# A change to a kernel

A Trainium2 kernel in raw Bass. Each change is traced through the code before it is run; then its result is given, and at the end why.

## The inputs

From the reference program:

~~~python
kernel_name = 'mk_conv_seq_d1_conv_nchw512_ab5a8a'
~~~

The reference program's inputs, by name, type and shape:

~~~text
x: float32 [8, 512, 52, 52]
L0_conv_w_off1: float32 [3, 512, 1, 1]
L0_conv_b_off1: float32 [3]
L0_conv_w1: float32 [256, 512, 1, 1]
L0_conv_b1: float32 [256]
L0_conv_g1: float32 [256]
L0_conv_bb1: float32 [256]
L0_conv_m1: float32 [256]
L0_conv_v1: float32 [256]
L0_conv_w_off2: float32 [27, 256, 3, 3]
L0_conv_b_off2: float32 [27]
L0_conv_w2: float32 [512, 256, 3, 3]
L0_conv_b2: float32 [512]
L0_conv_g2: float32 [512]
L0_conv_bb2: float32 [512]
L0_conv_m2: float32 [512]
L0_conv_v2: float32 [512]
~~~

## The kernel

This version passes the check below. Parts that the changes do not touch are left out, as marked.

~~~python
from contextlib import ExitStack
import numpy as np
import concourse.bass as bass
from concourse import mybir
N_IMAGES, C_OUT, HEIGHT, WIDTH = 8, 512, 52, 52
C_MID = C_OUT // 2
IMAGE = HEIGHT * WIDTH
P = 128
PIXELS = N_IMAGES * IMAGE
TILES = PIXELS // P
CHUNK = 13
CHUNKS = TILES // CHUNK
CHUNK_PX = CHUNK * P
TAPS = 9
PLAN = 5 * TAPS
GROUP_TILES = 4
BLOCK_PX = GROUP_TILES * P
SUPER_TILES = (GROUP_TILES,) * (TILES // GROUP_TILES - 1) + (3, 2)
FIRST_TILE = tuple(sum(SUPER_TILES[:s]) for s in range(len(SUPER_TILES)))
# ... lines 20 to 23 left out
GATHERS = 18
VALS = 3
TABLE_ROWS = PIXELS + WIDTH
EPS, SLOPE = 1e-5, 0.1
# ... lines 28 to 35 stand in the diff
TURNS = ((0, 3), (3, 4), (7, 3), (10, 3))
DY = 32
SLOTS = 8
def pixel_constants():
    g = np.arange(PIXELS)
    y, x, first = g % IMAGE // WIDTH, g % WIDTH, g // IMAGE * IMAGE + WIDTH
# ... lines 42 to 54 stand in the diff
    ALU, ACT, AX = mybir.AluOpType, mybir.ActivationFunctionType, mybir.AxisListType
    ds = bass.ds
    table1 = nc.dram_tensor("table1", [TABLE_ROWS, 2 * C_MID], f32, kind="Internal").ap()
    table2 = nc.dram_tensor("table2", [TABLE_ROWS, 2 * C_MID], f32, kind="Internal").ap()
    plan2 = nc.dram_tensor("plan2", [P, TILES + 1, PLAN], f32, kind="Internal").ap()
    KT1 = C_OUT // P
    KT2 = C_MID // P
    N1 = C_MID + 4
    N_OFF = 3 * TAPS
    SLABS = TAPS * KT2
    NORMS = 5
    with ExitStack() as ctx:
        def sb(name, shape, dt=f32):
            return ctx.enter_context(nc.sbuf_tensor(name, shape, dt))
        def sem(name):
            return ctx.enter_context(nc.semaphore(name))
        early = ctx.enter_context(ExitStack())
        def early_sb(name, shape, dt=f32):
            return early.enter_context(nc.sbuf_tensor(name, shape, dt))
# ... lines 74 to 76 left out
        val_lo = sb("val_lo", [P, VALS, KT2, BLOCK_PX], f32r)
        norm2_cols = sb("norm2_cols", [P, NORMS, KT1])
        bias2 = sb("bias2", [P, KT1])
# ... lines 80 to 87 stand in the diff
        h_stage = area_a[:, 0:CHUNK * C_MID].rearrange("p (t c) -> p t c", t=CHUNK)
        h_t = area_a[:, CHUNK * C_MID:CHUNK * C_MID + KT2 * CHUNK_PX].rearrange("p (k n) -> p k n", k=KT2)
        Q_SIZE = P + CHUNK_PX + WIDTH
        area_b = early_sb("area_b", [P, SLOTS * 4 * C_MID + Q_SIZE])
        HALF_SLABS = SLABS // 2
        w2_raw = area_b[:, 0:HALF_SLABS * C_OUT].rearrange("p (s n) -> p s n", s=HALF_SLABS)
        at = HALF_SLABS * C_OUT
# ... lines 95 to 107 stand in the diff
            nonlocal at
            at += n
            assert at <= C_SIZE, at
            return area_c[:, at - n:at]
        woff_sb = part(KT2 * TAPS * DY).rearrange("p (k x n) -> p k x n", k=KT2, x=3)
        weights1 = part(4 * TILES).rearrange("p (q t) -> p q t", q=4)
# ... lines 114 to 186 stand in the diff
                count[0] += 1
                ins.then_inc(done, 1)
                dve.wait_ge(done, count[0])
            return link, count
        def table_writes(eng, table, source, c, half, written):
            j, n = HALVES[half]
            for row, col in ((WIDTH, 0), (0, C_MID)):
                dst = table[ds(c * CHUNK_PX + row + j * P, n * P), col:col + C_MID]
                eng.dma_start(dst.rearrange("(t p) c -> p t c", p=P), source[:, j:j + n, 0:C_MID])\
                    .then_inc(written, 16)
        with ExitStack() as phase:
            def sem(name):
                return phase.enter_context(nc.semaphore(name))
# ... lines 200 to 210 left out
            table_written = [sem("table_written_a"), sem("table_written_b")]
# ... lines 212 to 216 left out
            w2_split = sem("w2_split")
            om_ready = sem("om_ready")
            gate_ready = sem("gate_ready")
# ... lines 220 to 226 stand in the diff
                      for j in range(CHUNK)]
            MOST_BACK = max(X_BACK)
            def x_tile(j):
# ... lines 230 to 234 left out
            def _(sp):
                sp.dma_start(w1_sb, w1.rearrange("(k p) n -> p k n", p=P)).then_inc(first_loaded, 16)
                sp.dma_start(norm1_sb, norm1.unsqueeze(0).to_broadcast([P, NORMS, C_MID]))\
                    .then_inc(first_loaded, 16)
                for c in range(CHUNKS):
                    for quarter, (j, n) in enumerate(QUARTERS):
                        if c:
                            sp.wait_ge(x_split, CHUNK * (c - 1) + j + n)
# ... lines 243 to 246 left out
                        if c == 0 and quarter == 0:
                            for dst, src in (
                                (norm2_sb, norm2.unsqueeze(0).to_broadcast([P, NORMS, C_OUT])),
# ... lines 250 to 256 stand in the diff
                                sp.dma_start(dst, src).then_inc(const_loaded, 16)
                            for k in range(KT2):
# ... lines 259 to 262 left out
            def _(pool):
                nc.gpsimd.memset(offsets1_flat[:, 0:C_MID], 0.0).then_inc(edge_cleared, 1)
# ... lines 265 to 277 left out
            def _(pe):
                pe.sem_inc(x_used, MOST_BACK)
# ... lines 280 to 292 left out
            def _(act):
                def root(norm, nth):
                    act.wait_ge(var_ready, nth)
# ... lines 296 to 303 left out
                def copy_y(c, j):
                    for half, (j0, n) in enumerate(HALVES):
                        if j == j0:
                            act.wait_ge(table_written[half], (c + 1) * 32)
                    act.wait_ge(x_used, c * CHUNK + j + 1 + MOST_BACK)
                    nc.scalar.activation(y_stage[:, j, :], y_bank(j)[:, 0:C_MID], ACT.Copy)
                    nc.scalar.activation(offsets1[:, ds(c * CHUNK + j, 1), :],
                                         y_bank(j)[:, C_MID:C_MID + 3].unsqueeze(1), ACT.Copy).then_inc(y_copied, 1)
                    for half, (j0, n) in enumerate(HALVES):
                        if j == j0 + n - 1:
                            act.wait_ge(y_copied, c * CHUNK + 6 + j0 + n)
                            table_writes(act, table1, y_stage, c, half, table_written[half])
# ... lines 316 to 322 stand in the diff
                        upper(c, j)
                        if j >= 2:
# ... lines 325 to 333 left out
                act.sem_inc(y_copied, 6)
                for half in range(2):
                    act.sem_inc(table_written[half], 32)
# ... lines 337 to 347 left out
            def _(dve):
# ... lines 349 to 393 left out
                def plan(nth):
                    tile0, n = PLANS[nth]
                    dve.wait_ge(y_copied, tile0 + n + 6)
                    steps = [0]
                    def link_in_plan(ins):
# ... lines 399 to 405 stand in the diff
                def chunk(c, first=False, last=False, slabs=()):
                    slabs = list(slabs)
# ... lines 408 to 422 left out
                chunk(CHUNKS - 1, last=True)
                plan(1)
# ... lines 425 to 435 stand in the diff
            convolved = sem("convolved")
# ... lines 437 to 480 stand in the diff
                    if t >= SLOTS:
# ... lines 482 to 647 stand in the diff
        gather2 = sb("gather2", [P, GATHERS, 4 * C_MID])
        val = sb("val", [P, VALS, GROUP_TILES, C_MID])
# ... lines 650 to 652 left out
        with ExitStack() as phase:
            def sem(name):
                return phase.enter_context(nc.semaphore(name))
# ... lines 656 to 658 left out
            gathered = [sem(f"gathered2_{s}") for s in range(GATHERS)]
            near_scaled = sem("near_scaled")
            lines_ready = sem("lines_ready")
            line_scaled = sem("line_scaled")
            sampled = sem("sampled3")
# ... lines 664 to 814 left out
                def add_far(it, r, i):
                    dve.wait_ge(near_scaled, units_to(it, r, i))
                    near = gather2[:, slot(r, i), 0:2 * C_MID]
                    nc.vector.scalar_tensor_tensor(out=near, in0=gather2[:, slot(r, i), 2 * C_MID:4 * C_MID],
                                                   scalar=weight(r, i, 1), in1=near,
                                                   op0=ALU.mult, op1=ALU.add).then_inc(lines_ready, 1)
# ... lines 821 to 862 left out
            def _(pe):
                def transpose(it, r):
                    pe.wait_ge(sampled, units_to(it, r, tiles_of(r) - 1))
                    if exists(it, r - 2):
                        pe.wait_ge(lo_ready, taps_to(it, r - 2))
                    for i in range(tiles_of(r)):
                        for kt in range(KT2):
                            last = nc.tensor.transpose(psum_val[:, r % 2, kt, i * P:(i + 1) * P],
                                                       val[:, r % VALS, i, kt * P:(kt + 1) * P], ident[:, :])
                    last.then_inc(transposed, 1)
                def multiply(it, r):
                    n, k = tiles_of(r) * P, r % TAPS
                    pe.wait_ge(lo_ready, taps_to(it, r))
                    for oc in range(KT1):
                        if k == 0 and exists(it, r - 1):
                            pe.wait_ge(evacuated, (super_of(it, r) - 1) * KT1 + oc + 1)
                        for kt in range(KT2):
                            w = k * KT2 + kt
                            for a, b in ((w2_hi, val_hi), (w2_hi, val_lo), (w2_lo, val_hi)):
                                last = nc.tensor.matmul(
# ... lines 883 to 885 left out
                        last.then_inc(multiplied, 1)
                def step(it, r):
                    if exists(it, r):
                        transpose(it, r)
# ... lines 890 to 902 stand in the diff
        "norm1": np.stack([a[n] for n in ("g1", "v1", "m1", "bb1", "b1")]),
        "w_off2": np.pad(a["w_off2"].transpose(3, 1, 2, 0), ((0, 0), (0, 0), (0, 0), (0, DY - 3 * TAPS)))
# ... lines 905 to 907 left out
        "norm2_col": np.stack([a[n] for n in ("g2", "v2", "m2", "bb2", "b2")])
        .reshape(5, C_OUT // P, P).transpose(2, 0, 1),
# ... lines 910 to 916 stand in the diff
    nc = bacc.Bacc("TRN2", target_bir_lowering=False, num_devices=1)
    args = [nc.dram_tensor(k, v.shape, mybir.dt.from_np(v.dtype), kind="ExternalInput").ap()
# ... lines 919 to 923 left out
~~~

## The check

Each version is built for the chip and then run in the instruction-level simulator with its race detector on. The run must end, and the outputs must be finite and agree with the reference within bounds. A version can fail by a data race, a semaphore race, a deadlock, NaN or inf, wrong values, a read of memory that it has not written, or a refusal by the build. The simulator fills memory that was never written with NaN and refuses most reads of bytes that still belong to an earlier tile. The race detector takes semaphore waits and drains, with what follows from them, as order. Queue order serves between TensorE's matmuls and transposes, except in the row-tile case below; on another engine it does not order a compute instruction's write after an earlier compute instruction's read, whatever the distance. It also counts as data races, when nothing orders them, two engines on one PSUM bank and 32-partition quadrant, reads included; two matmuls from different row tiles of one tiling mode into one bank and quadrant; and two Pool instructions in which different Q7 cores both read or both write the same 16 partitions, the cores being counted from each operand's start partition. A wait on an engine's compute instruction covers its earlier compute instructions. Most reads of SBUF or PSUM bytes last written under another tensor's name are refused, padding included.

## Change 1, to the kernel above

~~~diff
--- before.py
+++ after.py
@@ -28,8 +28,6 @@
 ROUND = 1.5 * 2.0**23
 HALVES = ((0, 6), (6, 7))
 QUARTERS = ((0, 3), (3, 3), (6, 3), (9, 4))
-BLOCKS = ((0, 3), (3, 3), (6, 3), (9, 2), (11, 2))
-CHUNK_ROWS = CHUNK_PX // WIDTH
 BAND_ROWS = 8
 BAND = BAND_ROWS * WIDTH
 BANDS = ((0, 4), (4, 3), (7, 3), (10, 3))
@@ -42,13 +40,16 @@
     where = np.zeros((TILES + 1, P, 3), np.float32)
     where[0, :, 2] = WIDTH
     where[1:] = np.stack([y, x, first], -1).reshape(TILES, P, 3)
-    shift = np.array([[k // 3 - 1 for k in range(TAPS)] + [k % 3 - 1 for k in range(TAPS)]], np.float32)
-    return where.transpose(1, 0, 2).copy(), shift
+    grid = np.zeros((TILES + 1, P, 2 * TAPS), np.float32)
+    for k in range(TAPS):
+        grid[1:, :, k] = (y + k // 3 - 1).reshape(TILES, P)
+        grid[1:, :, TAPS + k] = (x + k % 3 - 1).reshape(TILES, P)
+    return where.transpose(1, 0, 2).copy(), grid.transpose(1, 0, 2).copy()
 def pieces(first, count):
     end = (first // IMAGE + 1) * IMAGE
     cut = end - first if first < end < first + count else count // 2
     return [((first + o) // IMAGE, (first + o) % IMAGE, o, n) for o, n in ((0, cut), (cut, count - cut))]
-def deformable_kernel(nc, x, w1, norm1, w_off2, w2, norm2, norm2_col, b_off1, b_off2, where, shift,
+def deformable_kernel(nc, x, w1, norm1, w_off2, w2, norm2, norm2_col, b_off1, b_off2, where, grid,
                       identity, out):
     f32, f32r = mybir.dt.float32, mybir.dt.float32r
     u32, u16 = mybir.dt.uint32, mybir.dt.uint16
@@ -80,8 +81,7 @@
         ident = sb("ident", [P, P])
         boff1 = sb("boff1", [P, 3])
         boff2 = sb("boff2", [P, N_OFF])
-        shifts = sb("shifts", [P, 2 * TAPS])
-        plan_sb = early_sb("plan_sb", [P, CHUNK, PLAN])
+        plan_sb = early_sb("plan_sb", [P, CHUNK + 1, PLAN])
         area_a = early_sb("area_a", [P, KT1 * CHUNK_PX + KT1 * N1])
         x_sb = area_a[:, 0:KT1 * CHUNK_PX].rearrange("p (k n) -> p k n", k=KT1)
         w1_sb = area_a[:, KT1 * CHUNK_PX:].rearrange("p (k n) -> p k n", k=KT1)
@@ -95,13 +95,13 @@
         norm1_sb = area_b[:, at:at + NORMS * C_MID].rearrange("p (v n) -> p v n", v=NORMS)
         at += NORMS * C_MID
         norm2_sb = area_b[:, at:at + NORMS * C_OUT].rearrange("p (v n) -> p v n", v=NORMS)
-        gather1 = area_b[:, 0:SLOTS * 4 * C_MID].rearrange("p (s q c) -> p s q c", s=SLOTS, q=4)
+        gather1 = area_b[:, 0:SLOTS * 4 * C_MID].rearrange("p (s n) -> p s n", s=SLOTS)
         at = SLOTS * 4 * C_MID
-        q_sb = area_b[0:3 * DY, at:at + Q_SIZE]
+        q_sb = area_b[0:3 * DY + 1, at:at + Q_SIZE]
         X_SLOTS = 4
         x_hi, x_lo = (v[:, :, :, :].rearrange("p b k n -> p (b k n)")[:, 0:X_SLOTS * C_OUT]
                       .rearrange("p (s k n) -> p s k n", s=X_SLOTS, k=KT1) for v in (val_hi, val_lo))
-        C_SIZE = 4246
+        C_SIZE = 4265
         area_c = early_sb("area_c", [P, C_SIZE])
         at = 0
         def part(n):
@@ -114,73 +114,55 @@
         index1 = part(TILES).bitcast(u32)
         bias1 = part(C_MID)
         where_sb = part((TILES + 1) * 3).rearrange("p (t v) -> p t v", v=3)
-        om = part(CHUNK * N_OFF).rearrange("p (t n) -> p t n", t=CHUNK)
-        spot = part(CHUNK * 2 * TAPS)
-        corner = part(CHUNK * 2 * TAPS)
-        near = part(CHUNK * 2 * TAPS)
-        far = part(CHUNK * 2 * TAPS)
-        gate = part(CHUNK * TAPS)
-        fold = part(3 * DY)
+        om = part(CHUNK * TAPS * 3)
+        WIDE = (CHUNK + 1) * 2 * TAPS
+        spot = part(WIDE)
+        corner = part(WIDE)
+        hat_near = part(WIDE)
+        hat_far = part(WIDE)
+        gate = part((CHUNK + 1) * TAPS)
+        fold = part(DY)[0:3 * DY + 1, :]
+        minus_one = part(1)
+        plus_one = part(1)
         offsets1_flat = part(TILES * 3)
         zeros = part(WIDTH)
         offsets1 = offsets1_flat.rearrange("p (t v) -> p t v", t=TILES)
         psum_t = early.enter_context(nc.psum_tensor("psum_t", [P, 8 * 512], f32))
         gather_cleared = sem("gather_cleared")
-        def offsets_of(tiles, k):
-            return om.rearrange("p t n -> p (t n)")[:, 0:tiles * 3 * k].rearrange("p (t n) -> p t n", t=tiles)
-        def sample_plan(dve, link, gate_ready, om_ready, tiles, k, raw, slot, wts, rows,
-                        gate_count, base=1):
-            n = tiles * 2 * k
-            o = offsets_of(tiles, k)
+        def offsets_of(tiles):
+            return om[:, 0:tiles * 3].rearrange("p (t n) -> p t n", t=tiles)
+        def sample_plan(dve, link, gate_ready, om_ready, tiles, raw, slot, wts, rows, gate_count):
+            n = tiles * 2
+            o = offsets_of(tiles)
             def two(t):
                 return t[:, 0:n].rearrange("p (t v) -> p t v", t=tiles)
             def axis(t, a):
-                return two(t)[:, :, a * k:(a + 1) * k]
-            b_off = (boff1 if k == 1 else boff2)[:, 0:3 * k]
+                return two(t)[:, :, a:a + 1]
             yx = where_sb[:, ds(slot, tiles), 0:2]
             first = where_sb[:, ds(slot, tiles), 2:3]
-            m = gate[:, 0:tiles * k].rearrange("p (t k) -> p t k", k=k)
-            nc.vector.tensor_tensor(o, raw, b_off.unsqueeze(1).to_broadcast([P, tiles, 3 * k]), ALU.add)\
+            m = gate[:, 0:tiles].unsqueeze(2)
+            nc.vector.tensor_tensor(o, raw, boff1[:, 0:3].unsqueeze(1).to_broadcast([P, tiles, 3]), ALU.add)\
                 .then_inc(om_ready, 1)
-            dve.wait_ge(om_ready, gate_count + base)
-            if k == 1:
-                link(nc.vector.tensor_tensor(two(spot), o[:, :, 0:2], yx, ALU.add))
-            else:
-                for a in range(2):
-                    last = nc.vector.tensor_tensor(
-                        axis(spot, a), yx[:, :, a:a + 1].to_broadcast([P, tiles, k]),
-                        shifts[:, a * k:(a + 1) * k].unsqueeze(1).to_broadcast([P, tiles, k]), ALU.add)
-                link(last)
-                link(nc.vector.tensor_tensor(two(spot), o[:, :, 0:2 * k], two(spot), ALU.add))
+            dve.wait_ge(om_ready, gate_count + 1)
+            link(nc.vector.tensor_tensor(two(spot), o[:, :, 0:2], yx, ALU.add))
             link(nc.vector.tensor_scalar(two(corner), two(spot), 0.0, float(HEIGHT - 1), ALU.max, ALU.min))
             link(nc.vector.tensor_scalar(two(corner), two(corner), -0.5, ROUND, ALU.add, ALU.add))
             link(nc.vector.tensor_scalar(two(corner), two(corner), ROUND, None, ALU.subtract))
             link(nc.vector.tensor_tensor(two(spot), two(spot), two(corner), ALU.subtract))
-            link(nc.vector.tensor_scalar(two(near), two(spot), -1.0, 1.0, ALU.mult, ALU.add))
-            link(nc.vector.scalar_tensor_tensor(out=two(near), in0=two(spot), scalar=1.0, in1=two(near),
+            link(nc.vector.tensor_scalar(two(hat_near), two(spot), -1.0, 1.0, ALU.mult, ALU.add))
+            link(nc.vector.scalar_tensor_tensor(out=two(hat_near), in0=two(spot), scalar=1.0, in1=two(hat_near),
                                                 op0=ALU.add, op1=ALU.min))
-            link(nc.vector.tensor_scalar(two(far), two(spot), -1.0, 2.0, ALU.mult, ALU.add))
-            link(nc.vector.scalar_tensor_tensor(out=two(far), in0=two(far), scalar=0.0, in1=two(spot),
+            link(nc.vector.tensor_scalar(two(hat_far), two(spot), -1.0, 2.0, ALU.mult, ALU.add))
+            link(nc.vector.scalar_tensor_tensor(out=two(hat_far), in0=two(hat_far), scalar=0.0, in1=two(spot),
                                                 op0=ALU.max, op1=ALU.min))
             dve.wait_ge(gate_ready, gate_count)
-            if k == 1:
-                for t in (near, far):
-                    last = nc.vector.scalar_tensor_tensor(out=axis(t, 0), in0=axis(t, 0), scalar=0.0, in1=m,
-                                                          op0=ALU.max, op1=ALU.mult)
-                link(last)
-                for q, (ty, tx) in enumerate(((near, near), (far, near), (near, far), (far, far))):
-                    nc.vector.scalar_tensor_tensor(
-                        out=wts(q), in0=axis(tx, 1), scalar=0.0,
-                        in1=axis(ty, 0), op0=ALU.max, op1=ALU.mult)
-            else:
-                for v, t in enumerate((near, far)):
-                    nc.vector.tensor_scalar(wts(v), axis(t, 1), 0.0, None, ALU.max)
-                    nc.vector.scalar_tensor_tensor(out=wts(2 + v), in0=axis(t, 0), scalar=0.0, in1=m,
-                                                   op0=ALU.max, op1=ALU.mult)
+            for v, t in enumerate((hat_near, hat_far)):
+                nc.vector.tensor_scalar(wts(v), axis(t, 1), 0.0, None, ALU.max)
+                nc.vector.scalar_tensor_tensor(out=wts(2 + v), in0=axis(t, 0), scalar=0.0, in1=m,
+                                               op0=ALU.max, op1=ALU.mult)
             link(nc.vector.scalar_tensor_tensor(out=axis(spot, 0), in0=axis(corner, 0), scalar=float(WIDTH),
                                                 in1=axis(corner, 1), op0=ALU.mult, op1=ALU.add))
-            link(nc.vector.tensor_tensor(rows, axis(spot, 0),
-                                         first.to_broadcast([P, tiles, k]), ALU.add))
+            link(nc.vector.tensor_tensor(rows, axis(spot, 0), first, ALU.add))
         def linker(dve, done):
             count = [0]
             def link(ins):
@@ -220,7 +202,7 @@
             chain = sem("chain")
             setup = sem("setup")
             block = phase.enter_context(nc.Block())
-            CONSTS = 9
+            CONSTS = 8
             PLANS = ((0, CHUNK * TAPS), (CHUNK * TAPS, TILES - CHUNK * TAPS))
             X_SLOT = [j % X_SLOTS for j in range(CHUNK - 1)] + [2]
             X_BACK = [next(b for b in range(1, CHUNK) if X_SLOT[(j - b) % CHUNK] == X_SLOT[j])
@@ -250,7 +232,6 @@
                                 (norm2_cols[:, :, :], norm2_col),
                                 (boff1[:, :], b_off1.to_broadcast([P, 3])),
                                 (boff2[:, :], b_off2.to_broadcast([P, N_OFF])),
-                                (shifts[:, :], shift.to_broadcast([P, 2 * TAPS])),
                                 (ident[:, :], identity),
                                 (where_sb, where),
                             ):
@@ -316,7 +297,7 @@
                 def modulation(nth):
                     n = PLANS[nth][1]
                     act.wait_ge(om_ready, nth + 2)
-                    nc.scalar.activation(gate[:, 0:n].unsqueeze(2), offsets_of(n, 1)[:, :, 2:3], ACT.Sigmoid)\
+                    nc.scalar.activation(gate[:, 0:n].unsqueeze(2), offsets_of(n)[:, :, 2:3], ACT.Sigmoid)\
                         .then_inc(gate_ready, 1)
                 def chunk(c, first=False, last=False):
                     for j in range(CHUNK):
@@ -399,7 +380,7 @@
                         steps[0] += 1
                         ins.then_inc(chain, 1)
                         dve.wait_ge(chain, nth * PLAN_STEPS_1 + steps[0])
-                    sample_plan(dve, link_in_plan, gate_ready, om_ready, n, 1, offsets1[:, tile0:tile0 + n, :],
+                    sample_plan(dve, link_in_plan, gate_ready, om_ready, n, offsets1[:, tile0:tile0 + n, :],
                                 tile0 + 1, lambda q: weights1[:, q, tile0:tile0 + n].unsqueeze(2),
                                 index1[:, tile0:tile0 + n].unsqueeze(2), nth + 1)
                     assert steps[0] == PLAN_STEPS_1, steps
@@ -425,11 +406,15 @@
         with ExitStack() as phase:
             def sem(name):
                 return phase.enter_context(nc.semaphore(name))
-            fold_ready = sem("fold_ready")
-            q_cleared = sem("q_cleared")
+            h_other = phase.enter_context(nc.sbuf_tensor("h_other", [P, CHUNK, C_MID], f32))
+            grid_sb = phase.enter_context(nc.sbuf_tensor("grid_sb", [P, 2, CHUNK + 1, 2 * TAPS], f32))
+            const_ready = sem("const_ready")
+            bias_ready = sem("bias_ready")
             gathered = [sem(f"gathered1_{s}") for s in range(SLOTS)]
+            near_scaled = sem("near1_scaled")
+            lines_ready = sem("lines1_ready")
+            upper_added = sem("upper1_added")
             sampled = sem("sampled")
-            summed = sem("summed")
             h_ready = sem("h_ready")
             h_transposed = sem("h_transposed")
             h_t_ready = sem("h_t_ready")
@@ -437,44 +422,71 @@
             folded = sem("folded")
             tail_kept = sem("tail_kept")
             turned = sem("turned")
-            table_written = [sem("table2_written_a"), sem("table2_written_b")]
-            om_ready = sem("om2_ready")
+            table_written = [[sem(f"table2_written_{half}{b}") for half in "ab"] for b in range(2)]
+            grid_loaded = [sem(f"grid_loaded_{b}") for b in range(2)]
             gate_ready = sem("gate2_ready")
+            hat_half = sem("hat_half")
+            hat_ready = sem("hat_ready")
             chain = sem("chain2")
             plan_written = sem("plan_written")
             block = phase.enter_context(nc.Block())
-            def t_bank(j):
-                b = 512 * (j % 4)
-                return psum_t[:, b:b + C_MID]
-            def conv_bank(c, b):
-                at = 512 * (4 + b % 2)
+            BAND_COUNT = CHUNKS * len(BANDS)
+            DRAIN = 14
+            PLACED = 9
+            CHAIN = 7
+            def h_buf(c):
+                return h_other[:, :, :] if c % 2 else h_stage
+            def t_slot(t):
+                at = 512 * (t % 2)
+                return psum_t[:, at:at + C_MID]
+            def conv_bank(band):
+                at = 512 * (2 + band % 2)
                 return psum_t[0:3 * DY, at:at + BAND]
-            def off_bank(c):
-                at = 512 * (6 + c % 2)
-                return psum_t[:, at:at + CHUNK * DY].rearrange("p (t n) -> p t n", t=CHUNK)
+            offs = psum_t[:, 4 * 512:5 * 512].rearrange("p (t n) -> p t n", n=DY)
+            def near_bank(t):
+                at = 512 * (5 + t % 2)
+                return psum_t[:, at:at + 2 * C_MID]
+            bias_psum = psum_t[:, 7 * 512:7 * 512 + C_MID]
             def q_cols(px, n):
                 return slice(P + px, P + px + n)
-            def bands_to(c, b):
-                return c * len(BANDS) + b + 1
-            def band_pieces(c, b, dy):
+            def last_tile(band):
+                c, b = divmod(band, len(BANDS))
+                return c * CHUNK + BANDS[b][0] + BANDS[b][1] - 1
+            BAND_AT = {last_tile(band): band for band in range(BAND_COUNT)}
+            def band_pieces(band, dy):
                 pieces, first = [], 0
                 for r in range(BAND_ROWS):
-                    row = (c * CHUNK_ROWS + b * BAND_ROWS + r) % HEIGHT
+                    row = (band * BAND_ROWS + r) % HEIGHT
                     if (dy, row) in ((0, HEIGHT - 1), (2, 0)):
                         pieces += [(first, r, False), (r, r + 1, True)]
                         first = r + 1
                 return [p for p in pieces + [(first, BAND_ROWS, False)] if p[0] < p[1]]
-            def folds_to(c, b):
-                return sum(len(band_pieces(n // len(BANDS), n % len(BANDS), dy))
-                           for n in range(bands_to(c, b)) for dy in range(3))
+            def folds_to(band):
+                return sum(len(band_pieces(n, dy)) for n in range(band + 1) for dy in range(3))
+            def plan_tiles(c):
+                return CHUNK + (c == CHUNKS - 1)
+            def wide(t, tiles):
+                return t[:, 0:tiles * 2 * TAPS].rearrange("p (t v) -> p t v", t=tiles)
+            def axis(t, tiles, a):
+                return wide(t, tiles)[:, :, a * TAPS:(a + 1) * TAPS]
+            def planned(c, tiles, v):
+                return plan_sb[:, 0:tiles, v * TAPS:(v + 1) * TAPS]
             @block.sync
             def _(sp):
+                def load_grid(c):
+                    n = plan_tiles(c)
+                    sp.dma_start(grid_sb[:, c % 2, 0:n, :], grid[:, c * CHUNK:c * CHUNK + n, :])\
+                        .then_inc(grid_loaded[c % 2], 16)
+                load_grid(0)
+                load_grid(1)
                 for c in range(CHUNKS):
-                    sp.wait_ge(chain, (c + 1) * PLAN_STEPS_2)
-                    sp.dma_start(plan2[:, c * CHUNK:(c + 1) * CHUNK, :], plan_sb[:, :, :]).then_inc(plan_written, 16)
-                sp.wait_ge(chain, (CHUNKS + 1) * PLAN_STEPS_2)
-                sp.dma_start(plan2[:, TILES:TILES + 1, :], plan_sb[:, 0:1, :]).then_inc(plan_written, 16)
-                sp.wait_ge(plan_written, (CHUNKS + 1) * 16)
+                    n = plan_tiles(c)
+                    sp.wait_ge(chain, (c + 1) * (CHAIN + 1))
+                    sp.wait_ge(hat_ready, c + 1)
+                    sp.dma_start(plan2[:, c * CHUNK:c * CHUNK + n, :], plan_sb[:, 0:n, :]).then_inc(plan_written, 16)
+                    if c + 2 < CHUNKS:
+                        load_grid(c + 2)
+                sp.wait_ge(plan_written, CHUNKS * 16)
             @block.gpsimd
             def _(pool):
                 for t in range(TILES):
@@ -482,166 +494,232 @@
                         pool.wait_ge(sampled, t + 1 - SLOTS)
                     pool.sem_inc(gather_cleared, 1)
                     nc.gpsimd.indirect_dma_start(
-                        gather1[:, t % SLOTS, :, :].rearrange("p q c -> p (q c)"), None,
+                        gather1[:, t % SLOTS, :], None,
                         table1, bass.IndirectOffsetOnAxis(ap=index1[:, t:t + 1], axis=0))\
                         .then_inc(gathered[t % SLOTS], 16)
             @block.tensor
             def _(pe):
-                def transpose_h(c, b):
-                    j0, n = BANDS[b]
-                    for j in range(j0, j0 + n):
-                        t = c * CHUNK + j
-                        pe.wait_ge(h_ready, t + 1)
-                        if t >= 4:
-                            pe.wait_ge(h_t_ready, t - 3)
-                        for kt in range(KT2):
-                            last = nc.tensor.transpose(t_bank(t)[:, kt * P:(kt + 1) * P],
-                                                       h_stage[:, j, kt * P:(kt + 1) * P], ident[:, :])
-                        last.then_inc(h_transposed, 1)
-                def convolve(c, b):
-                    j0, n = BANDS[b]
-                    pe.wait_ge(h_t_ready, c * CHUNK + j0 + n)
-                    if bands_to(c, b) > 2:
-                        pe.wait_ge(folded, folds_to(c, b - 2) if b >= 2 else folds_to(c - 1, b + 2))
-                    out_rows = conv_bank(c, b).rearrange("p (r x) -> p r x", x=WIDTH)
-                    for dx in (1, 0, 2):
-                        to, at, w = max(1 - dx, 0), max(dx - 1, 0), WIDTH - abs(dx - 1)
-                        for kt in range(KT2):
-                            h_rows = h_t[:, kt, b * BAND:(b + 1) * BAND].rearrange("p (r x) -> p r x", x=WIDTH)
-                            last = nc.tensor.matmul(out_rows[:, :, to:to + w], woff_sb[:, kt, dx, :],
-                                                    h_rows[:, :, at:at + w],
-                                                    start=(dx == 1 and kt == 0), stop=(dx == 2 and kt == KT2 - 1))
-                    last.then_inc(convolved, 1)
-                def turn(c, first, n):
+                def transpose_h(t):
+                    c, j = divmod(t, CHUNK)
+                    pe.wait_ge(h_ready, t + 1)
+                    if t >= 2:
+                        pe.wait_ge(h_t_ready, t - 1)
+                    for kt in range(KT2):
+                        last = nc.tensor.transpose(t_slot(t)[:, kt * P:(kt + 1) * P],
+                                                   h_buf(c)[:, j, kt * P:(kt + 1) * P], ident[:, :])
+                    last.then_inc(h_transposed, 1)
+                def convolve(band, nth):
+                    dx = (1, 0, 2)[nth]
+                    if nth == 0:
+                        pe.wait_ge(h_t_ready, last_tile(band) + 1)
+                        if band >= 2:
+                            pe.wait_ge(folded, folds_to(band - 2))
+                    out_rows = conv_bank(band).rearrange("p (r x) -> p r x", x=WIDTH)
+                    to, at, w = max(1 - dx, 0), max(dx - 1, 0), WIDTH - abs(dx - 1)
+                    b = band % len(BANDS)
+                    for kt in range(KT2):
+                        h_rows = h_t[:, kt, b * BAND:(b + 1) * BAND].rearrange("p (r x) -> p r x", x=WIDTH)
+                        last = nc.tensor.matmul(out_rows[:, :, to:to + w], woff_sb[:, kt, dx, :],
+                                                h_rows[:, :, at:at + w],
+                                                start=(nth == 0 and kt == 0), stop=(nth == 2 and kt == KT2 - 1))
+                    if nth == 2:
+                        last.then_inc(convolved, 1)
+                def turn(band):
+                    c, b = divmod(band, len(BANDS))
+                    first, n = TURNS[b]
+                    if band == BAND_COUNT - 1:
+                        n += 1
+                    pe.wait_ge(folded, folds_to(band))
+                    if b == 0 and c:
+                        pe.wait_ge(tail_kept, c)
+                        pe.wait_ge(chain, (c - 1) * (CHAIN + 1) + 1)
+                        pe.wait_ge(gate_ready, c)
                     for i in range(first, first + n):
-                        last = nc.tensor.matmul(off_bank(c if i < CHUNK else c + 1)[:, i % CHUNK, 0:N_OFF],
-                                                q_sb[:, q_cols((i - 1) * P, P)], fold[0:3 * DY, 0:N_OFF],
-                                                start=True, stop=True)
+                        last = nc.tensor.matmul(offs[:, i, 0:N_OFF], q_sb[:, q_cols((i - 1) * P, P)],
+                                                fold[:, 0:N_OFF], start=True, stop=True)
                     last.then_inc(turned, 1)
-                def turn_band(c, b):
-                    pe.wait_ge(folded, folds_to(c, b))
-                    if b == 0:
-                        pe.wait_ge(tail_kept, c + 1)
-                        if c >= 2:
-                            pe.wait_ge(om_ready, c - 1)
-                    turn(c, *TURNS[b])
-                pe.wait_ge(fold_ready, 1)
-                pe.wait_ge(q_cleared, 1)
-                for c in range(CHUNKS):
-                    for b in range(len(BANDS)):
-                        transpose_h(c, b)
-                        if b:
-                            turn_band(c, b - 1)
-                        elif c:
-                            turn_band(c - 1, len(BANDS) - 1)
-                        convolve(c, b)
-                turn_band(CHUNKS - 1, len(BANDS) - 1)
-                pe.wait_ge(om_ready, CHUNKS - 1)
-                turn(CHUNKS - 1, CHUNK, 1)
+                pe.wait_ge(const_ready, 1)
+                for t in range(TILES + DRAIN):
+                    if t < TILES:
+                        transpose_h(t)
+                    for nth in range(3):
+                        if t - 3 - nth in BAND_AT:
+                            convolve(BAND_AT[t - 3 - nth], nth)
+                    if t - PLACED in BAND_AT:
+                        turn(BAND_AT[t - PLACED])
             @block.scalar
             def _(act):
-                def copy_h_t(c, b):
-                    j0, n = BANDS[b]
-                    for j in range(j0, j0 + n):
-                        t = c * CHUNK + j
-                        act.wait_ge(h_transposed, t + 1)
-                        if c:
-                            act.wait_ge(convolved, bands_to(c - 1, min((j + 1) * P - 1, CHUNK_PX - 1) // BAND))
-                        nc.scalar.activation(h_t[:, :, j * P:(j + 1) * P],
-                                             t_bank(t).rearrange("p (k n) -> p k n", k=KT2),
-                                             ACT.Copy).then_inc(h_t_ready, 1)
-                def fold_band(c, b):
-                    act.wait_ge(convolved, bands_to(c, b))
-                    if b == 0:
-                        act.wait_ge(tail_kept, c + 1)
+                def near(t):
+                    act.wait_ge(gathered[t % SLOTS], (t // SLOTS + 1) * 16)
+                    if t >= 2:
+                        act.wait_ge(lines_ready, t - 1)
+                    nc.scalar.activation(near_bank(t), gather1[:, t % SLOTS, 0:2 * C_MID], ACT.Identity,
+                                         scale=weights1[:, 0, t:t + 1]).then_inc(near_scaled, 1)
+                def copy_h_t(t):
+                    c, j = divmod(t, CHUNK)
+                    act.wait_ge(h_transposed, t + 1)
+                    if c:
+                        act.wait_ge(convolved, (c - 1) * len(BANDS) + ((j + 1) * P - 1) // BAND + 1)
+                    nc.scalar.activation(h_t[:, :, j * P:(j + 1) * P],
+                                         t_slot(t).rearrange("p (k n) -> p k n", k=KT2),
+                                         ACT.Copy).then_inc(h_t_ready, 1)
+                def fold_band(band, dy):
+                    act.wait_ge(convolved, band + 1)
+                    c, b = divmod(band, len(BANDS))
+                    if b == 0 and c:
+                        act.wait_ge(tail_kept, c)
+                    rows = slice(dy * DY, (dy + 1) * DY)
+                    for r0, r1, outside in band_pieces(band, dy):
+                        n = (r1 - r0) * WIDTH
+                        to = q_sb[rows, q_cols(b * BAND + (r0 + 1 - dy) * WIDTH, n)]
+                        source = zeros[rows, 0:n] if outside else conv_bank(band)[rows, r0 * WIDTH:r1 * WIDTH]
+                        nc.scalar.activation(to, source, ACT.Copy).then_inc(folded, 1)
+                def keep_tail(c):
+                    act.wait_ge(folded, folds_to((c + 1) * len(BANDS) - 1))
+                    nc.scalar.activation(q_sb[0:3 * DY, q_cols(-P, P + WIDTH)],
+                                         q_sb[0:3 * DY, q_cols(CHUNK_PX - P, P + WIDTH)],
+                                         ACT.Copy).then_inc(tail_kept, 1)
+                def modulation(c):
+                    n = plan_tiles(c)
+                    act.wait_ge(turned, (c + 1) * len(BANDS))
+                    if c:
+                        act.wait_ge(chain, c * (CHAIN + 1))
+                    nc.scalar.activation(gate[:, 0:n * TAPS].rearrange("p (t k) -> p t k", k=TAPS),
+                                         offs[:, 0:n, 2 * TAPS:N_OFF], ACT.Sigmoid).then_inc(gate_ready, 1)
+                def hats(c):
+                    n = plan_tiles(c)
+                    act.wait_ge(chain, c * (CHAIN + 1) + 5)
+                    if c:
+                        act.wait_ge(plan_written, c * 16)
+                    nc.scalar.activation(wide(hat_near, n), wide(spot, n), ACT.Abs).then_inc(hat_half, 1)
+                    nc.scalar.activation(wide(hat_far, n), wide(spot, n), ACT.Abs,
+                                         bias=minus_one[:, 0:1]).then_inc(hat_half, 1)
+                    for v, hat in enumerate((hat_near, hat_far)):
+                        act.wait_ge(hat_half, 2 * c + v + 1)
+                        nc.scalar.activation(planned(c, n, v), axis(hat, n, 1), ACT.Relu,
+                                             scale=-1.0, bias=plus_one[:, 0:1])
+                        last = nc.scalar.activation(axis(hat, n, 0), axis(hat, n, 0), ACT.Relu,
+                                                    scale=-1.0, bias=plus_one[:, 0:1])
+                    last.then_inc(hat_ready, 1)
+                nc.scalar.activation(bias_psum, bias1, ACT.Copy).then_inc(bias_ready, 1)
+                act.wait_ge(const_ready, 1)
+                near(0)
+                for t in range(TILES + DRAIN):
+                    if t + 1 < TILES:
+                        near(t + 1)
+                    if 0 <= t - 2 < TILES:
+                        copy_h_t(t - 2)
                     for dy in range(3):
-                        rows = slice(dy * DY, (dy + 1) * DY)
-                        for r0, r1, outside in band_pieces(c, b, dy):
-                            n = (r1 - r0) * WIDTH
-                            to = q_sb[rows, q_cols(b * BAND + (r0 + 1 - dy) * WIDTH, n)]
-                            source = zeros[rows, 0:n] if outside else conv_bank(c, b)[rows, r0 * WIDTH:r1 * WIDTH]
-                            nc.scalar.activation(to, source, ACT.Copy).then_inc(folded, 1)
-                def keep_tail(c):
-                    act.wait_ge(folded, folds_to(c, len(BANDS) - 1))
-                    nc.scalar.activation(q_sb[:, q_cols(-P, P + WIDTH)], q_sb[:, q_cols(CHUNK_PX - P, P + WIDTH)],
-                                         ACT.Copy).then_inc(tail_kept, 1)
-                def modulation(count, tiles):
-                    act.wait_ge(om_ready, count)
-                    nc.scalar.activation(gate[:, 0:tiles * TAPS].rearrange("p (t k) -> p t k", k=TAPS),
-                                         om[:, 0:tiles, 2 * TAPS:], ACT.Sigmoid).then_inc(gate_ready, 1)
-                act.wait_ge(q_cleared, 1)
-                act.sem_inc(tail_kept, 1)
-                for c in range(CHUNKS):
-                    for b in range(len(BANDS)):
-                        copy_h_t(c, b)
-                        if b:
-                            fold_band(c, b - 1)
-                        elif c:
-                            fold_band(c - 1, len(BANDS) - 1)
-                            keep_tail(c - 1)
-                        for half, (j0, n) in enumerate(HALVES):
-                            if BANDS[b][0] < j0 + n <= BANDS[b][0] + BANDS[b][1]:
-                                act.wait_ge(h_ready, c * CHUNK + j0 + n)
-                                table_writes(act, table2, h_stage, c, half, table_written[half])
-                        if b == 1 and c:
-                            modulation(c, CHUNK)
-                fold_band(CHUNKS - 1, len(BANDS) - 1)
-                modulation(CHUNKS, CHUNK)
-                act.wait_ge(gate_ready, CHUNKS)
-                modulation(CHUNKS + 1, 1)
-                for half in range(2):
-                    act.wait_ge(table_written[half], CHUNKS * 32)
+                        if t - 7 - dy in BAND_AT:
+                            fold_band(BAND_AT[t - 7 - dy], dy)
+                    c, j = divmod(t, CHUNK)
+                    if j == 9 and 2 <= c <= CHUNKS:
+                        keep_tail(c - 2)
+                    if j == 10 and c >= 2:
+                        modulation(c - 2)
+                    if j == 12 and c >= 2:
+                        hats(c - 2)
+                    for half, (j0, n) in enumerate(HALVES):
+                        end = t - 1 - (j0 + n)
+                        if end >= 0 and end % CHUNK == 0 and end // CHUNK < CHUNKS:
+                            act.wait_ge(h_ready, end + j0 + n)
+                            table_writes(act, table2, h_buf(end // CHUNK), end // CHUNK, half,
+                                         table_written[end // CHUNK % 2][half])
+                modulation(CHUNKS - 1)
+                hats(CHUNKS - 1)
+                for buffer in range(2):
+                    for half in range(2):
+                        act.wait_ge(table_written[buffer][half], len(range(buffer, CHUNKS, 2)) * 32)
             @block.vector
             def _(dve):
                 for dy in range(3):
                     rows = slice(dy * DY, (dy + 1) * DY)
-                    last = nc.vector.tensor_copy(fold[rows, 0:DY], ident[rows, dy * DY:(dy + 1) * DY])
-                last.then_inc(fold_ready, 1)
+                    nc.vector.tensor_copy(fold[rows, 0:DY], ident[rows, dy * DY:(dy + 1) * DY])
+                nc.vector.tensor_copy(fold[3 * DY:3 * DY + 1, 0:N_OFF], boff2[3 * DY:3 * DY + 1, :])
                 nc.vector.memset(zeros, 0.0)
-                nc.vector.memset(q_sb, 0.0).then_inc(q_cleared, 1)
-                def sample_h(c, b):
-                    j0, n = BLOCKS[b]
+                nc.vector.memset(minus_one, -1.0)
+                nc.vector.memset(plus_one, 1.0)
+                nc.vector.memset(q_sb[0:3 * DY, :], 0.0)
+                nc.vector.memset(q_sb[3 * DY:3 * DY + 1, :], 1.0).then_inc(const_ready, 1)
+                dve.wait_ge(bias_ready, 1)
+                def add_far(t):
+                    dve.wait_ge(near_scaled, t + 1)
+                    nc.vector.scalar_tensor_tensor(
+                        out=gather1[:, t % SLOTS, 0:2 * C_MID], in0=gather1[:, t % SLOTS, 2 * C_MID:4 * C_MID],
+                        scalar=weights1[:, 1, t:t + 1], in1=near_bank(t), op0=ALU.mult, op1=ALU.add)\
+                        .then_inc(lines_ready, 1)
+                def add_upper(t):
+                    c, j = divmod(t, CHUNK)
                     for half in range(2):
-                        if j0 == HALVES[half][0] and c:
-                            dve.wait_ge(table_written[half], c * 32)
-                            dve.wait_ge(h_transposed, (c - 1) * CHUNK + HALVES[half][0] + HALVES[half][1])
-                    for q in range(4):
-                        for j in range(j0, j0 + n):
-                            t = c * CHUNK + j
-                            if q == 0:
-                                dve.wait_ge(gathered[t % SLOTS], (t // SLOTS + 1) * 16)
-                            else:
-                                dve.wait_ge(summed, 3 * (c * CHUNK + j0) + (q - 1) * n + j - j0 + 1)
-                            v = h_stage[:, j, :]
-                            ins = nc.vector.scalar_tensor_tensor(
-                                out=v, in0=gather1[:, t % SLOTS, q, :], scalar=weights1[:, q, t:t + 1],
-                                in1=bias1 if q == 0 else v, op0=ALU.mult, op1=ALU.add)
-                            ins.then_inc(sampled if q == 3 else summed, 1)
-                    for j in range(j0, j0 + n):
-                        dve.wait_ge(sampled, c * CHUNK + j + 1)
-                        v = h_stage[:, j, :]
-                        nc.vector.scalar_tensor_tensor(out=v, in0=v, scalar=SLOPE, in1=v, op0=ALU.mult,
-                                                       op1=ALU.max).then_inc(h_ready, 1)
-                def plan_chunk(c, tiles):
+                        if j == HALVES[half][0] and c >= 2:
+                            dve.wait_ge(table_written[c % 2][half], c // 2 * 32)
+                            dve.wait_ge(h_transposed, (c - 2) * CHUNK + HALVES[half][0] + HALVES[half][1])
+                    dve.wait_ge(lines_ready, t + 1)
+                    nc.vector.scalar_tensor_tensor(
+                        out=h_buf(c)[:, j, :], in0=gather1[:, t % SLOTS, 0:C_MID],
+                        scalar=weights1[:, 2, t:t + 1], in1=bias_psum, op0=ALU.mult, op1=ALU.add)\
+                        .then_inc(upper_added, 1)
+                def add_lower(t):
+                    dve.wait_ge(upper_added, t + 1)
+                    v = h_buf(t // CHUNK)[:, t % CHUNK, :]
+                    nc.vector.scalar_tensor_tensor(
+                        out=v, in0=gather1[:, t % SLOTS, C_MID:2 * C_MID],
+                        scalar=weights1[:, 3, t:t + 1], in1=v, op0=ALU.mult, op1=ALU.add)\
+                        .then_inc(sampled, 1)
+                def activate(t):
+                    c, j = divmod(t, CHUNK)
+                    dve.wait_ge(sampled, t + 1)
+                    v = h_buf(c)[:, j, :]
+                    nc.vector.scalar_tensor_tensor(out=v, in0=v, scalar=SLOPE, in1=v,
+                                                   op0=ALU.mult, op1=ALU.max).then_inc(h_ready, 1)
+                def link(ins, nth):
+                    ins.then_inc(chain, 1)
+                    dve.wait_ge(chain, nth)
+                def place(c):
+                    n, at = plan_tiles(c), c * (CHAIN + 1)
+                    s, k = wide(spot, n), wide(corner, n)
+                    dve.wait_ge(turned, (c + 1) * len(BANDS))
+                    dve.wait_ge(grid_loaded[c % 2], (c // 2 + 1) * 16)
                     if c:
+                        dve.wait_ge(hat_ready, c)
                         dve.wait_ge(plan_written, c * 16)
-                    dve.wait_ge(turned, min((c + 1) * len(BANDS), CHUNKS * len(BANDS) + 1))
-                    steps = [0]
-                    def link_in_chunk(ins):
-                        steps[0] += 1
-                        ins.then_inc(chain, 1)
-                        dve.wait_ge(chain, c * PLAN_STEPS_2 + steps[0])
-                    sample_plan(dve, link_in_chunk, gate_ready, om_ready, tiles, TAPS, off_bank(c)[:, 0:tiles, 0:N_OFF],
-                                c * CHUNK, lambda q: plan_sb[:, 0:tiles, q * TAPS:(q + 1) * TAPS],
-                                plan_sb[:, 0:tiles, 4 * TAPS:PLAN].bitcast(u32), c + 1, base=0)
-                    assert steps[0] == PLAN_STEPS_2, steps
-                for c in range(CHUNKS):
-                    for b in range(len(BLOCKS)):
-                        sample_h(c, b)
-                        if b == 2 and c:
-                            plan_chunk(c - 1, CHUNK)
-                plan_chunk(CHUNKS - 1, CHUNK)
-                plan_chunk(CHUNKS, 1)
+                    link(nc.vector.tensor_tensor(s, offs[:, 0:n, 0:2 * TAPS], grid_sb[:, c % 2, 0:n, :], ALU.add), at + 1)
+                    link(nc.vector.tensor_scalar(k, s, 0.0, float(HEIGHT - 1), ALU.max, ALU.min), at + 2)
+                    link(nc.vector.tensor_scalar(k, k, -0.5, ROUND, ALU.add, ALU.add), at + 3)
+                    link(nc.vector.tensor_scalar(k, k, ROUND, None, ALU.subtract), at + 4)
+                    link(nc.vector.tensor_tensor(s, s, k, ALU.subtract), at + 5)
+                    link(nc.vector.scalar_tensor_tensor(out=axis(corner, n, 0), in0=axis(corner, n, 0),
+                                                        scalar=float(WIDTH), in1=axis(corner, n, 1),
+                                                        op0=ALU.mult, op1=ALU.add), at + 6)
+                    nc.vector.tensor_tensor(planned(c, n, 4).bitcast(u32), axis(corner, n, 0),
+                                            where_sb[:, c * CHUNK:c * CHUNK + n, 2:3].to_broadcast([P, n, TAPS]),
+                                            ALU.add).then_inc(chain, 1)
+                def modulate(c):
+                    n = plan_tiles(c)
+                    m = gate[:, 0:n * TAPS].rearrange("p (t k) -> p t k", k=TAPS)
+                    dve.wait_ge(gate_ready, c + 1)
+                    dve.wait_ge(hat_ready, c + 1)
+                    for v, hat in enumerate((hat_near, hat_far)):
+                        last = nc.vector.tensor_tensor(planned(c, n, 2 + v), axis(hat, n, 0), m, ALU.mult)
+                    last.then_inc(chain, 1)
+                for t in range(TILES + 1):
+                    if t < TILES:
+                        add_far(t)
+                    if t:
+                        add_lower(t - 1)
+                    if t < TILES:
+                        add_upper(t)
+                    if t:
+                        activate(t - 1)
+                    c, j = divmod(t, CHUNK)
+                    if j == 11 and c:
+                        place(c - 1)
+                    if j == 1 and c >= 2:
+                        modulate(c - 2)
+                for c in (CHUNKS - 2, CHUNKS - 1):
+                    if c == CHUNKS - 1:
+                        place(c)
+                    modulate(c)
         early.close()
         psum_acc = ctx.enter_context(nc.psum_tensor("psum_acc", [P, KT1, BLOCK_PX], f32))
         psum_val = ctx.enter_context(nc.psum_tensor("psum_val", [P, 2, KT2, BLOCK_PX], f32))
@@ -890,13 +968,12 @@
                     if exists(it, r - 2):
                         multiply(it, r - 2)
                 position(pe, step, after=2)
-PLAN_STEPS_1 = 12
-PLAN_STEPS_2 = 12
+PLAN_STEPS_1 = 11
 def kernel(**inputs):
     import concourse.bacc as bacc
     from concourse.bass_utils import run_bass_kernel_spmd as run
     a = {k.removeprefix("L0_conv_"): np.asarray(v) for k, v in inputs.items()}
-    where, shift = pixel_constants()
+    where, grid = pixel_constants()
     arrays = {
         "x": a["x"].reshape(N_IMAGES, C_OUT, IMAGE),
         "w1": np.pad(np.concatenate([a["w1"][:, :, 0, 0], a["w_off1"][:, :, 0, 0]]), ((0, 1), (0, 0))).T,
@@ -910,7 +987,7 @@
         "b_off1": a["b_off1"].reshape(1, 3),
         "b_off2": a["b_off2"].reshape(1, 3 * TAPS),
         "where": where,
-        "shift": shift,
+        "grid": grid,
         "identity": np.eye(P, dtype=np.float32),
     }
     arrays = {k: np.ascontiguousarray(v) for k, v in arrays.items()}
~~~

### Trace

1. Hunks in order.
- BLOCKS and CHUNK_ROWS are dropped.
- `pixel_constants` returns `grid`, [P, 170, 18], in place of `shift`; the kernel signature follows.
- `shifts` is removed and `plan_sb` grows to CHUNK + 1.
- `gather1` becomes [p, s, n]; `q_sb` gains row 96; C_SIZE becomes 4265.
- `area_c` parts change: wider hats and gate, `fold` is 97 rows by 32 columns, and `minus_one` and `plus_one` are new.
- `sample_plan` serves only k = 1, with separable weights; CONSTS is 8 and PLAN_STEPS_1 is 11.
- Phase 2 gains `h_other`, `grid_sb`, new semaphores and PSUM banks: 0-1 transposes, 2-3 conv, 4 `offs`, 5-6 near, 7 bias.
- SP, Pool, PE, ACT and DVE bodies of phase 2 are rewritten as tile-by-tile pipelines with fixed lags.

2. Does `area_c` fit? TILES = 21632/128 = 169. Parts: 576 + 676 + 169 + 256 + 510 = 2187; om 351 gives 2538; four of 252 give 3546; gate 126 gives 3672; fold 32 gives 3704; two singles give 3706; 507 gives 4213; 52 gives 4265. The assert `at <= C_SIZE` holds exactly. First-phase plans use at most 117 tiles: 234 of 252 columns, 117 of 126 gates and 351 of om.

3. PLAN_STEPS_1: the links are spot, clamp, round, subtract, spot minus corner, near twice, far twice, row, rows: 11. CONSTS: one printed entry (`shifts`) leaves the list, so 9 becomes 8. Both agree. The unlinked `wts` writes precede a linked instruction on DVE, whose wait covers them.

4. Space in phase 2: `h_other` adds 13312 bytes and `grid_sb` 2016. The early areas are 2520 + 30784 + 40144 + 17060 = 90508. Declarations at lines 74 to 76 are left out, so the total cannot be formed.

5. Operands: `fold[96:97]`, copied from `boff2[96:97]`, and `q_sb[96:97]` start at partition 96, a quadrant boundary. `q_sb` row 96 is set to 1.0, and `keep_tail` and `fold_band` write only rows 0 to 95, so the bias row survives. `add_far` and `add_upper` each take one PSUM input; the Trainium skill's PSUM page allows at most one such tensor for VectorE. Who writes `bias_psum`? ACT, with `bias_ready`, which DVE waits on. No fault.

6. Near banks: `near(2)` waits `lines_ready` 1, so `add_far(0)` has left bank 5. `near(3)` waits 2 for bank 6. Gather slots: Pool at t = 8 waits `sampled` 1, after `add_lower(0)`; ACT's read came before through `near_scaled` and `lines_ready`. Transpose slots: `transpose_h(2)` waits `h_t_ready` 1. Each closes.

7. First chunk on PE and ACT. BANDS are (0,4), (4,3), (7,3), (10,3), so last tiles are 3, 6, 9, 12 for bands 0 to 3, and 16 for band 4. `convolve(0, ·)` runs at t = 6, 7, 8; `fold_band(0, dy)` on ACT at t = 10, 11, 12; `turn(0)` on PE at t = 12. Band 3 folds at t = 19, 20, 21, and `turn(3)` comes at t = 21. For b = 0 and c = 0 the `tail_kept` wait is skipped by `if b == 0 and c`. Chunk 0 gets through its folds and turns.

8. Band 4, the first of chunk 1. Its fold is called where `t - 7 - dy` equals 16, so `fold_band(4, 0)` comes at ACT iteration t = 23. There c = 1 and b = 0, and the code does `act.wait_ge(tail_kept, c)`: `tail_kept` must reach 1. Who increments it? Only `keep_tail`, with `.then_inc(tail_kept, 1)`. The old `act.sem_inc(tail_kept, 1)` is removed, and no other engine's printed phase-2 body increments it.

9. When is `keep_tail(0)` issued? `if j == 9 and 2 <= c <= CHUNKS: keep_tail(c - 2)`, with `c, j = divmod(t, CHUNK)`. The argument 0 needs c = 2, j = 9, so t = 35. At t = 22 (c = 1, j = 9) the test fails because c is below 2. Could the outer c have been changed? It is assigned in the same iteration just before the tests, and the c inside `fold_band` is local. So ACT reaches the wait at t = 23 with the sole increment behind it in its own stream, at t = 35. ACT stops for ever.

10. Could another engine release it? PE at t = 25 runs `turn(4)`, which waits `folded` at `folds_to(4)`; those folds are the stuck ones, so PE stops too. DVE needs `near_scaled` from ACT: ACT had issued `near(24)` in iteration 23, so `add_far(25)` never starts. Pool then runs out of `sampled`, and SP waits `chain` 8. All wait on ACT.

11. The same offset appears elsewhere: `modulation(0)` is at t = 36 and `hats(0)` at t = 38, while `turn(4)` at PE t = 25 waits `gate_ready` 1, and DVE's `modulate(0)` at t = 27 waits `gate_ready` 1 and `hat_ready` 1. Even without the `tail_kept` wait, PE would stall at 25 before `transpose_h(26)`, which ACT's `copy_h_t(26)` at t = 28 needs before ACT could reach 36. A second cycle stands on its own.

12. Is a race met earlier? Bank 4 near the end: `modulation(12)` on ACT and the first add of `place(12)` on DVE both read `offs`. `modulation(12)` waits `chain` 96, and `place(12)` waits `turned` 52, `hat_ready` 12 and `plan_written` 192; no wait orders one before the other. That would be a bank conflict, but it lies far past tile 23 and is never reached. In the first 23 tiles, turns read `q_sb` columns clear of later folds: `turn(0)` takes pixels -128 to 255, and band 1's lowest fold starts at 416 - 52 = 364. `turn(1)` takes 256 to 767, and band 2 starts at 780. The h buffers are fresh for chunks 0 and 1. No race was found there.

13. Ranking. The ACT wait in `fold_band(4, 0)` for a `tail_kept` increment twelve iterations later in the same queue holds on every schedule and is met first; the `gate_ready` cycle is a second certain hang, and the bank 4 read pair comes only at the tail. The forecast is that the kernel stops in the second phase, at chunk 1, with its engines waiting on one another.

Verdict before the run: it deadlocks (chance of passing: 3 in 100).

### Result

The version deadlocked.

~~~text
DeadlockException: Deadlock detected!
simulate(): machine quiescent with 12 timeline(s) still parked — deadlock:
  Core 0: ACT waits for an instruction of its own.
  The program has branches, so an instruction said to be still to come may never run.
  Core 0: ACT is stuck at I-3701 (Activation, kernel.py:576): tail_kept (Sem144) is 0 and must be >= 1. ACT I-3809 (Activation, kernel.py:579) would add 1, but comes 70 instructions after this wait, on the same engine; 11 more instructions would add to it.
  Core 0: PL is stuck at I-1502 (EventSemaphore, just before kernel.py:496): sampled (Sem138) is 24 and must be >= 25. DVE I-5409 (TensorScalarPtr, kernel.py:665) would add 1, but comes 1 instruction after I-5407, where DVE is stuck; 144 more instructions would add to it.
  Core 0: DVE is stuck at I-5407 (TensorScalarPtr, kernel.py:647): near1_scaled (Sem135) is 25 and must be >=
~~~

## Trying a fix

Steps 8 to 11 found this. Sem144 `tail_kept` stays 0 at I-3701; its increment I-3809 is 70 ACT instructions later. `near1_scaled` 25 and `sampled` 24 are consequences. Repair: issue chunk work from `c - 1`, bounded before CHUNKS, and order step 12's bank-4 reads, shared by every chunk.

~~~diff
--- before.py
+++ after.py
@@ -614,10 +614,10 @@
                             fold_band(BAND_AT[t - 7 - dy], dy)
                     c, j = divmod(t, CHUNK)
-                    if j == 9 and 2 <= c <= CHUNKS:
-                        keep_tail(c - 2)
-                    if j == 10 and c >= 2:
-                        modulation(c - 2)
-                    if j == 12 and c >= 2:
-                        hats(c - 2)
+                    if j == 9 and 1 <= c < CHUNKS:
+                        keep_tail(c - 1)
+                    if j == 10 and 1 <= c < CHUNKS:
+                        modulation(c - 1)
+                    if j == 12 and 1 <= c < CHUNKS:
+                        hats(c - 1)
                     for half, (j0, n) in enumerate(HALVES):
                         end = t - 1 - (j0 + n)
@@ -681,4 +681,5 @@
                     dve.wait_ge(turned, (c + 1) * len(BANDS))
                     dve.wait_ge(grid_loaded[c % 2], (c // 2 + 1) * 16)
+                    dve.wait_ge(gate_ready, c + 1)
                     if c:
                         dve.wait_ge(hat_ready, c)
~~~

`keep_tail(0)` now runs at ACT tile 22 before band 4 folds at 23; `modulation(0)` at 23 precedes `place(0)` at DVE tile 24, and `hats(0)` follows at 25. Each helper still runs once per chunk, the last after the loop. The added `gate_ready` wait separates the reads of bank 4 and closes no cycle, since `modulation` needs only earlier `chain` counts. Left-out lines and an overlooked order later in the pipeline remain the risk. Chance of passing: 82 in 100.

The patched version passed the check.

The run confirms that the two hunks together end the deadlock and pass the check; no chip ran it. The patch cures the fault; the bank 4 hunk was not tested alone. It gives up the overlap of the sigmoid with `place`, and leaves `modulate`'s `gate_ready` wait redundant. "Each helper still runs once per chunk" is false: `keep_tail(12)` is never called. "`modulation` needs only earlier `chain` counts" omits its `turned` wait.

## Why change 1 failed

The rule comes from the code and the message: a queue cannot pass a wait whose increment stands behind it. Before the change, ACT called `keep_tail(c - 1)` right after the last fold of chunk `c - 1`, so it stood ahead of the next chunk's first fold. The bank 4 pair did not exist either: ACT's sigmoid read `om` in SBUF.

A chip would hang too: the Trainium skill's PSUM page calls ScalarE's queue strict FIFO.

The trace in hindsight. The forecast of a deadlock was right. Steps 8 and 9 decided it.

Step 10 is false in a detail: "PE at t = 25 runs `turn(4)`". DVE stops at `add_far(25)`, before `activate(24)`, so `h_ready` stays at 24 and PE stops at `transpose_h(24)`, which needs 25.

Step 11's second cycle recounts correctly; the first hunk removes it as well. Step 12 is right for the version it traces, where only the last chunk has the unordered bank 4 pair. With `modulation` moved to `c - 1`, and without the added wait, nothing would order it against `place` in any chunk. The patched version orders the two by `gate_ready`. Step 4 left the space total open; the build got through. Step 1 overstates the rewrite: in Pool's body only the view of `gather1` changes, and SP's body works chunk by chunk, not tile by tile.

To carry over. When a change spreads work over a software pipeline by fixed lags, compute for each cross-chunk semaphore the iteration of each wait and of the increments that can fill it. Increments that only the waiting engine can supply must stand ahead of the wait in its stream; those of another engine must not depend on anything behind the wait.
